# A change to a kernel

A Trainium2 kernel in raw Bass. Each change is traced through the code before it is run; then its result is given, and at the end why.

## The inputs

The reference program's inputs, by name, type and shape:

~~~text
L0_attn_X: float32 [2, 1024, 256]
L0_attn_ln_g: float32 [256]
L0_attn_ln_b: float32 [256]
L0_attn_Wq: float32 [256, 256]
L0_attn_bq: float32 [256]
L0_attn_Wk: float32 [256, 256]
L0_attn_bk: float32 [256]
L0_attn_Wv: float32 [256, 256]
L0_attn_bv: float32 [256]
L0_attn_Wo: float32 [256, 256]
L0_attn_bo: float32 [256]
L0_ffn_U: float32 [8, 256, 64]
L0_ffn_V: float32 [8, 64, 256]
L0_ffn_W1: float32 [256, 256]
L0_ffn_b1: float32 [256]
L0_ffn_W2: float32 [256, 8]
L0_ffn_b2: float32 [8]
~~~

## The kernel

This version passes the check below. Parts that the changes do not touch are left out, as marked.

~~~python
from contextlib import ExitStack
import concourse.bass as bass
from concourse import mybir
ALU = mybir.AluOpType
ACT = mybir.ActivationFunctionType
AX = mybir.AxisListType
F32 = mybir.dt.float32
F32R = mybir.dt.float32r
BF16 = mybir.dt.bfloat16
I32 = mybir.dt.int32
P = 128
HEADS = 16
DH = 16
HPG = 4
GROUPS = HEADS // HPG
VW = 32
CHUNK = 512
TPC = CHUNK // P
LN_EPS = 1e-5
MASKED = -1e30
RSQRT_MAGIC = float(0x5F3759DF)
DVE_RING, ACT_RING = 4, 3
PROBS = 3
ROWS = 3 * DH
HALF = P // 2
def max_units(chunk):
    units = []
    for t in range(chunk * TPC, (chunk + 1) * TPC):
        for k0 in range(0, (t + 1) * P, CHUNK):
            w = min(CHUNK, (t + 1) * P - k0)
            n = 2 if w <= 2 * P else 1
            units += [(t, k0, w, m, n, k0 + w == (t + 1) * P) for m in range(0, 2, n)]
    return units
def first_query(c, kt):
    return max(kt * P, c * CHUNK)
def block_of(n, chunks):
    return n // (chunks * GROUPS), n // GROUPS % chunks, n % GROUPS
def paced(items, k0, k1):
    total, at, out = sum(w for w, _ in items), 0, []
    for w, ev in items:
        out.append((k0 + (k1 - k0) * (at + w / 2) / total, ev))
        at += w
    return out
def project(b, c, ks):
    return [(0.4, ("xt", b, c, k)) for k in ks]
def finish(b, c, ks):
    ts = range(c * TPC, (c + 1) * TPC, 2)
    return ([(0.7, ("norm", b, c, k)) for k in ks] + [(1.7, ("r1", b, t)) for t in ts]
            + [(0.7, ("ln", 2, b, c, part)) for part in range(4)] + [(0.5, ("x1t", b, c, k)) for k in ks]
            + [(1.7, ("h", b, c, k)) for k in ks] + [(0.9, ("lg", b, c)), (0.1, ("weigh", b, c)), (0.9, ("alpha", b, c))])
def mixture(b, c):
    ts = range(c * TPC, (c + 1) * TPC)
    out = []
    for t in range(ts[0], ts[-1] + 3):
        out += [(1.7, ("vx", b, t))] * (t in ts) + [(0.5, ("avt", b, t - 1))] * (t - 1 in ts) + [(1.7, ("u", b, t - 2))] * (t - 2 in ts)
    out += [(0.5, ("ln", 3, b, c, 0)), (0.9, ("ln", 3, b, c, 1))]
    for i in range(2):
        out += [(0.5, ("ln", 3, b, c, 2 + i)), (0.0, ("store", b, c, i))]
    return out
def program_order(batches, chunks, parts):
    ks = range(parts)
    blocks = batches * chunks * GROUPS
    units = [max_units(c) for c in range(chunks)]
    todo = [(n, u) for n in range(blocks) for u in range(len(units[block_of(n, chunks)[1]]))]
    track = [(n, kt) for n in range(blocks) for kt in range(TPC * (block_of(n, chunks)[1] + 1))]
    begins = [track.index((n, 0)) for n in range(blocks)]
    last_kt = [TPC * (block_of(n, chunks)[1] + 1) - 1 for n in range(blocks)]
    needed = [sum(1 for m, _ in todo if m <= n) for n in range(blocks)]
    half = begins[chunks * GROUPS]
    qk1 = [(1.7, ("qk", 1, m, c, 1)) for c in range(chunks) for m in ks] + [(1.7, ("qk", 1, m, 0, 0)) for m in ks]
    ln1 = [(1.0, ("ln", 1, 1, c, part)) for c in range(chunks) for part in range(4)]
    side = paced([(1.7, ("v", 0, t)) for t in (4, 6)], 0, 2) + paced(ln1, 0.5, 5)
    side += paced([e for c in range(chunks) for e in project(1, c, ks)], 4, 6) + paced(qk1, 6, 16)
    side += paced([(1.7, ("qk", 1, m, 1, 0)) for m in ks], 17, 20)
    side += [(begins[GROUPS] + 12.0, ("load", 1, 0)), (begins[GROUPS] + 14.0, ("bo", 1, 0))]
    side += paced(finish(0, 0, ks), begins[GROUPS] + 3.5, begins[GROUPS] + 16) + paced(mixture(0, 0), begins[GROUPS] + 16, half + 0.5)
    side += paced([(1.7, ("v", 1, t)) for t in (0, 2, 4, 6)], half + 0.05, half + 5)
    side += paced(finish(0, 1, ks), half + 3.5, half + 13) + paced(mixture(0, 1), half + 13, half + 25)
    side += [(half + 14.0, ("load", 1, 1)), (half + 16.0, ("bo", 1, 1))]
    side += paced(finish(1, 0, ks), half + 25, half + 34) + paced(mixture(1, 0), half + 34, half + 47.5)
    side.sort(key=lambda e: e[0])
    order = [("load", 0, 0), ("weights", 0), ("load", 0, 1)]
    order += [("ln", 1, 0, c, part) for c in range(chunks) for part in range(4)]
# ... lines 84 to 88 left out
    def issue_max(upto):
        nonlocal issued
        while issued < min(upto, len(todo)):
            n, u = todo[issued]
            order.append(("max", n, u))
            issued += 1
            if issued in needed:
                order.append(("split", needed.index(issued)))
                due.append((issued + 2, needed.index(issued)))
            while due and issued >= due[0][0]:
                order.append(("rows", due.pop(0)[1]))
    def rows_upto(n):
        while due and due[0][1] <= n:
            order.append(("rows", due.pop(0)[1]))
    course = [(0, needed[0] + 3)] + [(begins[n] - 3.5, needed[n] + 2) for n in range(2, blocks)] + [(len(track), len(todo))]
    def target(k):
        for (k0, n0), (k1, n1) in zip(course, course[1:]):
            if k < k1:
                return n0 + (n1 - n0) * (k - k0) / (k1 - k0)
        return len(todo)
# ... lines 109 to 113 left out
                issue_max(issued + 1)
        order += [("kload", 0, g, c) for g in range(GROUPS)]
    order.append(("early", 1))
    for k in range(len(track) + 3):
        for m in range(2):
            if k < len(track):
                n, kt = track[k]
# ... lines 121 to 130 left out
            issue_max(int(target(k + (m + 1) / 2)))
            if 2 <= k < len(track) + 2 and m == 0 and track[k - 2][1] == last_kt[track[k - 2][0]]:
                order += [("drain", track[k - 2][0]), ("spread", track[k - 2][0])]
            while side and side[0][0] < k + (m + 1) / 2:
                order.append(side.pop(0)[1])
        if 0 < k <= len(track):
            order.append(("value", *track[k - 1]))
    order += [e for _, e in finish(1, chunks - 1, ks)] + [e for _, e in mixture(1, chunks - 1)]
    return order
def block_kernel(nc, x, vecs, rows, wq, wk, wv, wo, w1, w2, vt, ut, out):
    NB, S, D = x.shape
    T = S // P
    C = S // CHUNK
    KC = D // P
    E = w2.shape[1]
    ER = vt.shape[1]
    RC = ER // P
    G = GROUPS
    units = [max_units(c) for c in range(C)]
    order = program_order(NB, C, KC)
    x_v = x.rearrange("b (t p) d -> b p t d", p=P)
    out_v = out.rearrange("b (t p) d -> b p t d", p=P)
    with ExitStack() as ctx:
        def sb(name, shape, dt=F32):
            return ctx.enter_context(nc.sbuf_tensor(name, shape, dt))
        def sem(name):
            return ctx.enter_context(nc.semaphore(name))
# ... lines 158 to 164 left out
        cols = sb("cols", [P, 5, KC])
        flat = sb("flat", [P, 2 * D + E])
        ident = sb("ident", [P, P])
        ident_b = sb("ident_b", [P, P], BF16)
        mask = sb("mask", [P, P], BF16)
        x_in = sb("x_in", [P, T, D])
        x1 = sb("x1", [P, T, D])
        xt = sb("xt", [P, C, KC, CHUNK])
        qk = sb("qk", [P, 2, 2, C, KC, CHUNK])
        va = sb("va", [P, T, HEADS, DH, 2])
        stq = [sb(f"stq{g}", [P, 2, CHUNK], F32R) for g in range(G)]
        stk = [sb(f"stk{g}", [P, C, 2, CHUNK], F32R) for g in range(G)]
        pr = [sb(f"pr{i}", [P, HPG, CHUNK]) for i in range(PROBS)]
        mx = sb("mx", [P, 2, C, 2, 2, TPC])
        mhl = sb("mhl", [P, 2, 2, 2, 2, TPC], F32R)
        mrow = sb("mrow", [4 * HPG * 2, 2, P], F32R)
        av_raw = sb("av_raw", [P, 2, CHUNK])
        o_t = sb("o_t", [P, KC, 2, CHUNK])
        st6 = sb("st6", [P, 3, TPC, 6])
        mv = sb("mv", [P, 3, TPC, 2])
        nv = sb("nv", [P, 4, TPC])
        rstd = sb("rstd", [P, 3, TPC])
        lg = sb("lg", [P, C, TPC, E])
        le = sb("le", [P, C, TPC, E])
        sm = sb("sm", [P, C, TPC])
        alpha = sb("alpha", [P, C, TPC, E])
# ... lines 191 to 194 left out
        ps = ctx.enter_context(nc.psum_tensor("ps", [P, 8, CHUNK], F32))
# ... lines 196 to 198 left out
        s_w = {n: sem(f"s_w_{n}") for n in ("qk", "v", "o", "1", "2", "vt", "ut")}
# ... lines 200 to 203 left out
        s_stack_init = sem("s_stack_init")
        s_ones = sem("s_ones")
# ... lines 206 to 210 left out
        s_dve_full = sem("s_dve_full")
        s_dve_free = sem("s_dve_free")
        s_high = sem("s_high")
        s_stk = [[sem(f"s_stk{g}_{c}") for c in range(C)] for g in range(G)]
        s_stq = [sem(f"s_stq{g}") for g in range(G)]
        s_split = sem("s_split")
        s_rows = [sem(f"s_rows{i}") for i in range(2)]
        s_causal = sem("s_causal")
        s_value = sem("s_value")
        s_drain = sem("s_drain")
        s_spread = [sem(f"s_spread{i}") for i in range(2)]
        s_norm = sem("s_norm")
        s_x1 = sem("s_x1_done")
        s_logits = sem("s_logits")
        s_weighed = sem("s_weighed")
        s_y = sem("s_y")
        s_out = [sem(f"s_out{c}") for c in range(C)]
        def count(*kinds):
            return {ev: n + 1 for n, ev in enumerate(e for e in order if e[0] in kinds)}
        def count_ln(w):
            return {ev: n + 1 for n, ev in enumerate(e for e in order if e[0] == "ln" and e[1] == w and e[4] >= 2)}
        n_act = count("xt", "score", "x1t", "h", "avt")
        n_dve = count("qk", "v", "max", "rows", "r1", "lg", "vx", "u")
        n_high = count("qk")
        n_ln1, n_ln2, n_ln3 = count_ln(1), count_ln(2), count_ln(3)
        n_weigh, n_logits = count("weigh"), count("lg")
        n_split = count("split")
        n_value, n_norm = count("value"), count("norm")
        LOADS = 16 * 4
        def place(n):
            return block_of(n, C)
        def last_kt(c):
            return TPC * (c + 1) - 1
        def on_diagonal(n, kt):
            return kt >= place(n)[1] * TPC
        n_causal = {ev: n + 1 for n, ev in enumerate(e for e in order if e[0] == "value" and on_diagonal(*e[1:]))}
        dve_at, dve_before = {}, {}
        filled, at = [0] * DVE_RING, 0
        for ev in n_dve:
# ... lines 250 to 255 left out
        def act_bank(ev):
            return ps[:, DVE_RING + (n_act[ev] - 1) % ACT_RING, :]
        def dve_bank(ev):
            return ps[:, dve_at[ev], :]
        def dve_pair(ev):
            return ps[:, dve_at[ev]:dve_at[ev] + 2, :]
        def strip(i, n=ROWS):
            return slice(i * HALF, i * HALF + n)
        def probs(n, kt):
            return pr[(n_value["value", n, kt] - 1) % PROBS]
        def tile(t):
            return slice(t * P, (t + 1) * P)
        def normed(b, t):
            return x1[:, t, :] if b else pr[t // TPC][:, t % TPC // 2, t % 2 * D:(t % 2 + 1) * D]
        block = ctx.enter_context(nc.Block())
        @block.sync
        def _(sp):
            def weight(dst, src, name):
                sp.dma_start(dst, src.rearrange("(k p) n -> p k n", p=P)).then_inc(s_w[name], 16)
            for ev in order:
                kind, b = ev[:2]
# ... lines 277 to 289 left out
                if kind == "early":
                    for c in range(C):
                        sp.dma_start(x1[:, c * TPC:(c + 1) * TPC, :], x_v[b, :, c * TPC:(c + 1) * TPC, :]).then_inc(s_early[c], 16)
                    weight(w_o[:], wo, "o")
                    weight(w_1[:], w1, "1")
# ... lines 295 to 297 left out
                if kind in ("kload", "qload"):
                    _, _, g, c = ev
                    w = 1 if kind == "kload" else 0
                    sp.wait_ge(s_dve_free, n_dve["qk", b, KC - 1, c, w])
                    if kind == "kload" and b == 0 and c == 0:
                        sp.wait_ge(s_stack_init, g + 1)
                    if kind == "kload" and b:
                        sp.wait_ge(s_act_full, n_act["score", ((b - 1) * C + C - 1) * G + g, last_kt(C - 1), 1, 1])
                    if kind == "qload" and b + c:
                        n = (b * C + c - 1) * G + g
                        sp.wait_ge(s_act_full, n_act["score", n, last_kt(place(n)[1]), 1, 1])
                    done = s_stk[g][c] if kind == "kload" else s_stq[g]
                    to = stk[g][:, c] if kind == "kload" else stq[g]
                    for i in range(2):
                        head = slice((2 * g + i) * DH, (2 * g + i + 1) * DH)
                        both, one = strip(i, 2 * DH), slice(i * HALF + 2 * DH, i * HALF + ROWS)
                        if kind == "kload":
                            first, second = qk[head, 1, :, c], qk[head, 1, 0, c]
                        else:
                            high = qk[head, 0, 0, c].rearrange("p m s -> p (m s)").unsqueeze(1)
                            first, second = high.to_broadcast([DH, 2, KC * CHUNK]), qk[head, 0, 1, c]
                        sp.dma_start(to[both].bitcast(F32), first).then_inc(done, 16)
                        sp.dma_start(to[one].bitcast(F32), second).then_inc(done, 16)
                if kind == "rows":
                    n = ev[1]
                    g = place(n)[2]
                    sp.wait_ge(s_dve_free, n_dve[ev])
                    for i in range(2):
                        sp.dma_start(stq[g][i * HALF + ROWS:i * HALF + ROWS + 2].bitcast(F32),
                                     mrow[i * 4 * TPC:(i + 1) * 4 * TPC, n % 2, :].bitcast(F32)).then_inc(s_rows[n % 2], 16)
                if kind == "spread":
                    n = ev[1]
                    b, c, g = place(n)
                    sp.wait_ge(s_drain, n + 1)
                    if b + c:
                        before = divmod(b * C + c - 1, C)
                        sp.wait_ge(s_dve_full, n_dve["r1", before[0], before[1] * TPC + TPC - 2])
                    sp.dma_start(o_t[g % 2 * HALF:(g % 2 + 1) * HALF, g // 2], av_raw[:, n % 2, :]).then_inc(s_spread[n % 2], 16)
                if kind == "store":
                    _, _, c, i = ev
                    t = c * TPC + 2 * i
                    sp.wait_ge(s_y, n_ln3["ln", 3, b, c, 2 + i])
                    sp.dma_start(out_v[b, :, t:t + 2, :], x1[:, t:t + 2, :]).then_inc(s_out[c], 16)
            for c in range(C):
                sp.wait_ge(s_out[c], 16 * 2 * NB)
        @block.gpsimd
        def _(pool):
            pool.memset(ident[:], 0.0).then_inc(s_ident, 1)
            pool.wait_ge(s_ident, 1)
            pool.affine_select(out=ident[:], in_=ident[:], compare_op=ALU.not_equal, fill=1.0, base=0,
                               pattern=[[-1, P]], channel_multiplier=1).then_inc(s_ident, 1)
            for g in range(G):
                pool.memset(stk[g][:].bitcast(F32), -1.0).then_inc(s_stack_init, 1)
            pool.memset(ident_b[:], 0.0).then_inc(s_mask, 1)
            pool.memset(mask[:], 0.0).then_inc(s_mask, 1)
            pool.wait_ge(s_mask, 2)
            pool.affine_select(out=ident_b[:], in_=ident_b[:], compare_op=ALU.not_equal, fill=1.0, base=0,
                               pattern=[[-1, P]], channel_multiplier=1).then_inc(s_mask, 1)
            pool.affine_select(out=mask[:], in_=mask[:], compare_op=ALU.is_ge, fill=MASKED, base=0,
                               pattern=[[-1, P]], channel_multiplier=1).then_inc(s_mask, 1)
            pool.memset(va[:, :, :, :, 1:], 1.0).then_inc(s_ones, 1)
            for ev in order:
                kind, b = ev[:2]
                if kind == "bo":
                    c = ev[2]
                    if b + c == 0:
                        pool.wait_ge(s_flat, 16)
                    if b == 0:
                        pool.wait_ge(s_xh, n_ln1["ln", 1, 0, c, 3])
                    for t in range(c * TPC, (c + 1) * TPC):
                        if t % 2 == 0:
                            pool.wait_ge(s_x[t // 2], 16 * (b + 1))
                        pool.tensor_tensor(x_in[:, t, :], x_in[:, t, :], flat[:, D:2 * D], ALU.add).then_inc(s_bo, 1)
                if kind == "value" and ev in n_causal:
                    _, n, kt = ev
                    q0 = kt * P % CHUNK
                    blk = probs(n, kt)[:, :, q0:q0 + P]
                    pool.wait_ge(s_act_free, n_act["score", n, kt, 1, 1])
                    pool.affine_select(out=blk, in_=blk, compare_op=ALU.is_ge, fill=0.0, base=0,
                                       pattern=[[0, HPG], [1, P]], channel_multiplier=-1).then_inc(s_causal, 1)
        @block.scalar
        def _(act):
            act.wait_ge(s_cols, 16)
            nc.scalar.activation(le[:, 0, 0, 0:1], cols[:, 0, 0:1], ACT.Exp)
            for ev in order:
# ... lines 383 to 394 left out
                if kind == "qk":
                    _, _, m, c, w = ev
                    act.wait_ge(s_dve_full, n_dve[ev])
                    if b and m == 0:
                        for g in range(G):
                            act.wait_ge(s_stk[g][c] if w else s_stq[g], LOADS * (((b - 1) + 1) if w else (b - 1) * C + c + 1))
                    nc.scalar.activation(qk[:, w, 0, c, m].bitcast(F32R), dve_bank(ev),
                                         ACT.Identity, bias=cols[:, 2 + w, m:m + 1]).then_inc(s_high, 1)
                if kind == "score":
                    _, n, kt, m, i = ev
                    at0 = first_query(place(n)[1], kt) % CHUNK
                    if m == i == 0 and n_value["value", n, kt] > PROBS:
                        act.wait_ge(s_value, n_value["value", n, kt] - PROBS)
                    act.wait_ge(s_act_full, n_act[ev])
                    nc.scalar.activation(probs(n, kt)[:, 2 * i + m, at0:], act_bank(ev)[:, at0:],
                                         ACT.Exp, scale=DH ** -0.5).then_inc(s_act_free, 1)
                if kind == "drain":
                    n = ev[1]
                    act.wait_ge(s_value, n_value["value", n, last_kt(place(n)[1])])
                    if n >= 2:
                        act.wait_ge(s_spread[n % 2], 16 * (n // 2))
                    nc.scalar.activation(av_raw[:, n % 2, :], values_bank, ACT.Copy).then_inc(s_drain, 1)
                if kind == "weigh":
                    c = ev[2]
                    act.wait_ge(s_logits, n_logits["lg", b, c])
                    nc.scalar.activation(le[:, c], lg[:, c], ACT.Exp).then_inc(s_weighed, 1)
                if kind == "avt":
                    t = ev[2]
                    act.wait_ge(s_act_full, n_act[ev])
                    if t >= 2:
                        act.wait_ge(s_dve_full, n_dve["u", b, t - 2])
                    nc.scalar.activation(avt[:, t % 2, :], act_bank(ev), ACT.Copy).then_inc(s_act_free, 1)
        @block.vector
        def _(dve):
            done = [0]
            def link(ins):
                done[0] += 1
                ins.then_inc(s_dve, 1)
                dve.wait_ge(s_dve, done[0])
            def statistics(w, ts, src):
                for i, t in ts:
                    ins = nc.vector.bn_stats(st6[:, w, i, :], src(t))
                link(ins)
                for i, t in ts:
                    ins = nc.vector.bn_aggr(mv[:, w, i, :], st6[:, w, i, :])
                link(ins)
            def make_rstd(w):
                v, i, yy, t = (nv[:, n, :] for n in range(4))
                link(nc.vector.tensor_scalar(v, mv[:, w, :, 1], LN_EPS, None, ALU.add))
                link(nc.vector.tensor_scalar(i.bitcast(I32), v.bitcast(I32), 1, None, ALU.logical_shift_right))
                link(nc.vector.tensor_scalar(yy.bitcast(I32), i.bitcast(I32), -1.0, RSQRT_MAGIC, ALU.mult, ALU.add))
                for step in range(3):
                    link(nc.vector.tensor_tensor(t, yy, yy, ALU.mult))
                    link(nc.vector.scalar_tensor_tensor(i, t, -0.5, v, ALU.mult, ALU.mult))
                    dst = rstd[:, w, :] if step == 2 else yy
                    link(nc.vector.scalar_tensor_tensor(dst, i, 1.5, yy, ALU.add, ALU.mult))
            def normalize(w, ts, dst, src, done_):
                for i, t in ts:
                    ins = nc.vector.tensor_scalar(dst(t), src(t), mv[:, w, i, 0:1], rstd[:, w, i:i + 1], ALU.subtract, ALU.mult)
                ins.then_inc(done_, 1)
            def residual(t):
                return x_in[:, t, :]
            def mixed(t):
                return x1[:, t, :]
            for ev in order:
                kind, b = ev[:2]
                if kind == "ln":
# ... lines 462 to 477 left out
                    elif w == 2:
                        if part == 2 and b == 0:
                            dve.wait_ge(s_act_full, n_act["xt", 1, c, KC - 1])
                        if part == 2 and b:
                            dve.wait_ge(s_out[c], 16 * 2 * b)
                        normalize(1, ts, mixed, residual, s_x1)
                    else:
                        normalize(2, ts, mixed, mixed, s_y)
                if kind == "qk":
                    _, _, m, c, w = ev
                    if n_high[ev] == 1:
                        dve.wait_ge(s_cols, 16)
                        dve.wait_ge(s_flat, 16)
                    dve.wait_ge(s_high, n_high[ev])
                    nc.vector.scalar_tensor_tensor(
                        qk[:, w, 1, c, m].bitcast(F32R), dve_bank(ev), cols[:, 2 + w, m:m + 1],
                        qk[:, w, 0, c, m], ALU.add, ALU.subtract).then_inc(s_dve_free, 1)
                if kind == "v":
                    t = ev[2]
                    dve.wait_ge(s_dve_full, n_dve[ev])
                    if b:
                        dve.wait_ge(s_value, n_value["value", b * C * G - 1, last_kt(C - 1)])
                    nc.vector.tensor_tensor(
                        va[:, t:t + 2, :, :, 0],
                        dve_bank(ev).rearrange("p (t h d) -> p t h d", t=2, h=HEADS),
                        flat[:, 0:D].rearrange("p (h d) -> p h d", h=HEADS).unsqueeze(1).to_broadcast([P, 2, HEADS, DH]),
                        ALU.add).then_inc(s_dve_free, 1)
                if kind == "max":
                    _, n, u = ev
# ... lines 507 to 509 left out
                    if u == 0 and n >= 2:
                        dve.wait_ge(s_split, n_split["split", n - 2])
                    dst = mx[:, n % 2, k0 // CHUNK, :, m:m + heads, t % TPC]
                    src = dve_pair(ev)[:, :, 0:heads * w].rearrange("p i (m k) -> p i m k", k=w)
                    nc.vector.tensor_reduce(dst, src, AX.X, ALU.max).then_inc(s_dve_free, 1)
                    newest = n_dve[ev]
                if kind == "split":
                    n = ev[1]
                    dve.wait_ge(s_dve_free, newest)
                    whole = mx[:, n % 2, 0]
                    for part in range(place(n)[1]):
                        link(nc.vector.tensor_tensor(whole, whole, mx[:, n % 2, part + 1], ALU.max))
                    if n >= 2:
                        dve.wait_ge(s_dve_full, n_dve["rows", n - 2])
                    link(nc.vector.tensor_copy(mhl[:, n % 2, :, 0], whole))
                    nc.vector.tensor_tensor(mhl[:, n % 2, :, 1], whole, mhl[:, n % 2, :, 0].bitcast(F32),
                                            ALU.subtract).then_inc(s_split, 1)
                if kind == "rows":
                    n = ev[1]
                    dve.wait_ge(s_dve_full, n_dve[ev])
                    if n >= 2:
                        dve.wait_ge(s_rows[n % 2], 32 * (n // 2))
                    nc.vector.tensor_copy(mrow[:, n % 2, :], dve_bank(ev)[0:4 * HPG * 2, 0:P]).then_inc(s_dve_free, 1)
                if kind == "norm":
                    _, _, c, k = ev
                    for n in range((b * C + c) * G + 2 * k, (b * C + c) * G + 2 * k + 2):
                        dve.wait_ge(s_spread[n % 2], 16 * (n // 2 + 1))
                    link(nc.vector.reciprocal(o_t[:, k, 1, :], o_t[:, k, 1, :]))
                    nc.vector.tensor_tensor(o_t[:, k, 0, :], o_t[:, k, 0, :], o_t[:, k, 1, :], ALU.mult).then_inc(s_norm, 1)
                if kind == "r1":
                    t = ev[2]
                    dve.wait_ge(s_dve_full, n_dve[ev])
                    dve.wait_ge(s_bo, b * T + t + 2)
                    nc.vector.tensor_tensor(x_in[:, t:t + 2, :], dve_bank(ev).rearrange("p (t d) -> p t d", t=2),
                                            x_in[:, t:t + 2, :], ALU.add).then_inc(s_dve_free, 1)
                if kind == "lg":
                    c = ev[2]
                    dve.wait_ge(s_dve_full, n_dve[ev])
                    b2 = flat[:, 2 * D:].unsqueeze(1).to_broadcast([P, TPC, E])
                    nc.vector.tensor_tensor(lg[:, c], dve_bank(ev)[:, 0:TPC * E].rearrange("p (t e) -> p t e", t=TPC), b2,
                                            ALU.add).then_inc(s_dve_free, 1)
                    dve.wait_ge(s_dve_free, n_dve[ev])
                    link(nc.vector.tensor_reduce(sm[:, c], lg[:, c], AX.X, ALU.max))
# ... lines 553 to 576 left out
        def _(pe):
            def take_act(ev):
                if n_act[ev] > ACT_RING:
                    pe.wait_ge(s_act_free, n_act[ev] - ACT_RING)
                return act_bank(ev)
            def take_dve(ev):
                if dve_before[ev]:
                    pe.wait_ge(s_dve_free, dve_before[ev])
                return dve_bank(ev)
            def weights(name, b, n=16):
                if b == 0:
                    pe.wait_ge(s_w[name], n)
            def product(out_, lhs, rhs, n):
                for k in range(n):
                    last = nc.tensor.matmul(out_, lhs(k), rhs(k), start=(k == 0), stop=(k == n - 1))
                return last
            pe.wait_ge(s_ident, 2)
            for ev in order:
# ... lines 595 to 621 left out
                if kind == "max":
# ... lines 623 to 625 left out
                    if u == 0:
                        pe.wait_ge(s_stq[g], LOADS * (b * C + c + 1))
                        for i in range(c + 1):
                            pe.wait_ge(s_stk[g][i], LOADS * (b + 1))
                        if n == 0:
                            pe.wait_ge(s_mask, 4)
                    take_dve(ev)
                    banks = dve_pair(ev)
                    for m in range(heads):
                        for i in range(2):
                            last = nc.tensor.matmul(banks[:, i, m * w:(m + 1) * w], stq[g][strip(i), m0 + m, tile(t % TPC)],
                                                    stk[g][strip(i), k0 // CHUNK, m0 + m, 0:w], start=(m == 0),
                                                    stop=(m == heads - 1 and not diagonal))
                    if diagonal:
                        for i in range(2):
                            last = nc.tensor.matmul(banks[:, i, 0:heads * w].rearrange("p (m k) -> p m k", k=w)[:, :, w - P:],
                                                    ident_b[:], mask[:].unsqueeze(1).to_broadcast([P, heads, P]),
                                                    start=False, stop=True)
                    last.then_inc(s_dve_full, 1)
                if kind == "rows":
                    n = ev[1]
                    pe.wait_ge(s_split, n_split["split", n])
                    nc.tensor.transpose(take_dve(ev)[0:4 * HPG * 2, 0:P],
                                        mhl[:, n % 2].rearrange("p i a m t -> p (i a m t)").bitcast(F32),
                                        ident[:]).then_inc(s_dve_full, 1)
                if kind == "score":
                    _, n, kt, m, i = ev
                    b, c, g = place(n)
                    at0 = first_query(c, kt) % CHUNK
                    if i == 0:
                        if kt == 0 and m == 0:
                            if n == 0:
                                pe.wait_ge(s_stack_init, G)
                            pe.wait_ge(s_rows[n % 2], 32 * (n // 2 + 1))
                        take_act(("score", n, kt, m, 1))
                    bank = take_act(ev)
                    nc.tensor.matmul(bank[:, at0:], stk[g][strip(i, ROWS + 2), kt // TPC, m, tile(kt % TPC)],
                                     stq[g][strip(i, ROWS + 2), m, at0:],
                                     start=True, stop=True).then_inc(s_act_full, 1)
                if kind == "value":
                    _, n, kt = ev
                    b, c, g = place(n)
                    at0 = first_query(c, kt) % CHUNK
                    if ev in n_causal:
                        pe.wait_ge(s_causal, n_causal[ev])
                    else:
                        pe.wait_ge(s_act_free, n_act["score", n, kt, 1, 1])
                    if n_value[ev] == 1:
                        pe.wait_ge(s_ones, 1)
                    if g == 0:
                        pe.wait_ge(s_dve_free, n_dve["v", b, kt // 2 * 2])
# ... lines 677 to 724 left out
def kernel(**inputs):
# ... lines 726 to 730 left out
    D = x.shape[-1]
    n = D // P
    def by_pairs(v):
        return v.reshape(-1, HEADS // HPG, 2, n, DH).transpose(0, 3, 1, 2, 4).reshape(v.shape)
    def by_partition(v):
        return v.reshape(n, P).T
# ... lines 737 to 748 left out
    for name, v in ins.items():
        v = np.ascontiguousarray(v)
        arrays[f"in_{name}"] = v
        args.append(nc.dram_tensor(f"in_{name}", v.shape, mybir.dt.from_np(v.dtype), kind="ExternalInput").ap())
    out = nc.dram_tensor("out_y", x.shape, mybir.dt.from_np(x.dtype), kind="ExternalOutput").ap()
# ... lines 754 to 757 left out
~~~

## The check

Each version is built for the chip and then run in the instruction-level simulator with its race detector on. The run must end, and the outputs must be finite and agree with the reference within bounds. A version can fail by a data race, a semaphore race, a deadlock, NaN or inf, wrong values, a read of memory that it has not written, or a refusal by the build. The simulator fills memory that was never written with NaN and refuses most reads of bytes that still belong to an earlier tile. The race detector takes semaphore waits and drains, with what follows from them, as order. Queue order serves between TensorE's matmuls and transposes, except in the row-tile case below; on another engine it does not order a compute instruction's write after an earlier compute instruction's read, whatever the distance. It also counts as data races, when nothing orders them, two engines on one PSUM bank and 32-partition quadrant, reads included; two matmuls from different row tiles of one tiling mode into one bank and quadrant; and two Pool instructions in which different Q7 cores both read or both write the same 16 partitions, the cores being counted from each operand's start partition. A wait on an engine's compute instruction covers its earlier compute instructions. Most reads of SBUF or PSUM bytes last written under another tensor's name are refused, padding included.

## Change 1, to the kernel above

~~~diff
--- before.py
+++ after.py
@@ -5,7 +5,6 @@
 ACT = mybir.ActivationFunctionType
 AX = mybir.AxisListType
 F32 = mybir.dt.float32
-F32R = mybir.dt.float32r
 BF16 = mybir.dt.bfloat16
 I32 = mybir.dt.int32
 P = 128
@@ -21,8 +20,9 @@
 RSQRT_MAGIC = float(0x5F3759DF)
 DVE_RING, ACT_RING = 4, 3
 PROBS = 3
-ROWS = 3 * DH
-HALF = P // 2
+TERMS, PARTS = 6, 3
+ROWS = TERMS * DH
+RES = 3
 def max_units(chunk):
     units = []
     for t in range(chunk * TPC, (chunk + 1) * TPC):
@@ -56,6 +56,20 @@
     out += [(0.5, ("ln", 3, b, c, 0)), (0.9, ("ln", 3, b, c, 1))]
     for i in range(2):
         out += [(0.5, ("ln", 3, b, c, 2 + i)), (0.0, ("store", b, c, i))]
+    return out
+def with_parts(order):
+    out, pending, age = [], None, 0
+    for ev in order:
+        if pending and ev[0] in ("kload", "qload"):
+            out.append(pending)
+            pending = None
+        out.append(ev)
+        age += 1
+        if pending and (ev[0] == "qk" or age > 3):
+            out.append(pending)
+            pending = None
+        if ev[0] == "qk":
+            pending, age = ("part", *ev[1:]), 0
     return out
 def program_order(batches, chunks, parts):
     ks = range(parts)
@@ -114,7 +128,7 @@
                 issue_max(issued + 1)
         order += [("kload", 0, g, c) for g in range(GROUPS)]
     order.append(("early", 1))
-    for k in range(len(track) + 3):
+    for k in range(len(track) + 5):
         for m in range(2):
             if k < len(track):
                 n, kt = track[k]
@@ -131,6 +145,9 @@
             issue_max(int(target(k + (m + 1) / 2)))
             if 2 <= k < len(track) + 2 and m == 0 and track[k - 2][1] == last_kt[track[k - 2][0]]:
                 order += [("drain", track[k - 2][0]), ("spread", track[k - 2][0])]
+            for behind, half, events in ((3, 1, ("invert", "back")), (4, 1, ("repeat",))):
+                if m == half and behind <= k < len(track) + behind and track[k - behind][1] == last_kt[track[k - behind][0]]:
+                    order += [(kind, track[k - behind][0]) for kind in events]
             while side and side[0][0] < k + (m + 1) / 2:
                 order.append(side.pop(0)[1])
         if 0 < k <= len(track):
@@ -147,7 +164,7 @@
     RC = ER // P
     G = GROUPS
     units = [max_units(c) for c in range(C)]
-    order = program_order(NB, C, KC)
+    order = with_parts(program_order(NB, C, KC))
     x_v = x.rearrange("b (t p) d -> b p t d", p=P)
     out_v = out.rearrange("b (t p) d -> b p t d", p=P)
     with ExitStack() as ctx:
@@ -170,15 +187,19 @@
         x_in = sb("x_in", [P, T, D])
         x1 = sb("x1", [P, T, D])
         xt = sb("xt", [P, C, KC, CHUNK])
-        qk = sb("qk", [P, 2, 2, C, KC, CHUNK])
+        qk = sb("qk", [P, 2, C, PARTS, KC, CHUNK], BF16)
+        res = sb("res", [P, RES, CHUNK])
         va = sb("va", [P, T, HEADS, DH, 2])
-        stq = [sb(f"stq{g}", [P, 2, CHUNK], F32R) for g in range(G)]
-        stk = [sb(f"stk{g}", [P, C, 2, CHUNK], F32R) for g in range(G)]
+        stq = [sb(f"stq{g}", [P, HPG, CHUNK], BF16) for g in range(G)]
+        stk = [sb(f"stk{g}", [P, C, HPG, CHUNK], BF16) for g in range(G)]
         pr = [sb(f"pr{i}", [P, HPG, CHUNK]) for i in range(PROBS)]
         mx = sb("mx", [P, 2, C, 2, 2, TPC])
-        mhl = sb("mhl", [P, 2, 2, 2, 2, TPC], F32R)
-        mrow = sb("mrow", [4 * HPG * 2, 2, P], F32R)
+        mres = sb("mres", [P, 2, 2, TPC])
+        mhl = sb("mhl", [P, 2, PARTS, 2, 2, TPC], BF16)
+        mrow = sb("mrow", [PARTS * HPG * TPC, 2, P], BF16)
         av_raw = sb("av_raw", [P, 2, CHUNK])
+        sums = sb("sums", [P, 2, HPG * CHUNK // P])
+        srow = sb("srow", [HPG, 2, CHUNK])
         o_t = sb("o_t", [P, KC, 2, CHUNK])
         st6 = sb("st6", [P, 3, TPC, 6])
         mv = sb("mv", [P, 3, TPC, 2])
@@ -211,6 +232,8 @@
         s_dve_full = sem("s_dve_full")
         s_dve_free = sem("s_dve_free")
         s_high = sem("s_high")
+        s_mid = sem("s_mid")
+        s_low = sem("s_low")
         s_stk = [[sem(f"s_stk{g}_{c}") for c in range(C)] for g in range(G)]
         s_stq = [sem(f"s_stq{g}") for g in range(G)]
         s_split = sem("s_split")
@@ -219,6 +242,9 @@
         s_value = sem("s_value")
         s_drain = sem("s_drain")
         s_spread = [sem(f"s_spread{i}") for i in range(2)]
+        s_invert = sem("s_invert")
+        s_back = [sem(f"s_back{i}") for i in range(2)]
+        s_repeat = [sem(f"s_repeat{g}") for g in range(G)]
         s_norm = sem("s_norm")
         s_x1 = sem("s_x1_done")
         s_logits = sem("s_logits")
@@ -231,12 +257,12 @@
             return {ev: n + 1 for n, ev in enumerate(e for e in order if e[0] == "ln" and e[1] == w and e[4] >= 2)}
         n_act = count("xt", "score", "x1t", "h", "avt")
         n_dve = count("qk", "v", "max", "rows", "r1", "lg", "vx", "u")
-        n_high = count("qk")
+        n_high, n_part = count("qk"), count("part")
         n_ln1, n_ln2, n_ln3 = count_ln(1), count_ln(2), count_ln(3)
         n_weigh, n_logits = count("weigh"), count("lg")
         n_split = count("split")
         n_value, n_norm = count("value"), count("norm")
-        LOADS = 16 * 4
+        LOADS = 16 * 6
         def place(n):
             return block_of(n, C)
         def last_kt(c):
@@ -259,8 +285,8 @@
             return ps[:, dve_at[ev], :]
         def dve_pair(ev):
             return ps[:, dve_at[ev]:dve_at[ev] + 2, :]
-        def strip(i, n=ROWS):
-            return slice(i * HALF, i * HALF + n)
+        def half_of(g):
+            return slice(g % 2 * (P // 2), (g % 2 + 1) * (P // 2))
         def probs(n, kt):
             return pr[(n_value["value", n, kt] - 1) % PROBS]
         def tile(t):
@@ -298,9 +324,7 @@
                 if kind in ("kload", "qload"):
                     _, _, g, c = ev
                     w = 1 if kind == "kload" else 0
-                    sp.wait_ge(s_dve_free, n_dve["qk", b, KC - 1, c, w])
-                    if kind == "kload" and b == 0 and c == 0:
-                        sp.wait_ge(s_stack_init, g + 1)
+                    sp.wait_ge(s_low, n_part["part", b, KC - 1, c, w])
                     if kind == "kload" and b:
                         sp.wait_ge(s_act_full, n_act["score", ((b - 1) * C + C - 1) * G + g, last_kt(C - 1), 1, 1])
                     if kind == "qload" and b + c:
@@ -310,21 +334,19 @@
                     to = stk[g][:, c] if kind == "kload" else stq[g]
                     for i in range(2):
                         head = slice((2 * g + i) * DH, (2 * g + i + 1) * DH)
-                        both, one = strip(i, 2 * DH), slice(i * HALF + 2 * DH, i * HALF + ROWS)
-                        if kind == "kload":
-                            first, second = qk[head, 1, :, c], qk[head, 1, 0, c]
-                        else:
-                            high = qk[head, 0, 0, c].rearrange("p m s -> p (m s)").unsqueeze(1)
-                            first, second = high.to_broadcast([DH, 2, KC * CHUNK]), qk[head, 0, 1, c]
-                        sp.dma_start(to[both].bitcast(F32), first).then_inc(done, 16)
-                        sp.dma_start(to[one].bitcast(F32), second).then_inc(done, 16)
+                        heads = slice(2 * i, 2 * i + 2)
+                        own = qk[head, w, c].rearrange("p n m s -> p n (m s)")
+                        row = 0
+                        for part_of_q, parts_of_k in ((0, 3), (1, 2), (2, 1)):
+                            rows_ = slice(row, row + parts_of_k * DH)
+                            row = rows_.stop
+                            src = own[:, 0:parts_of_k] if w else own[:, part_of_q:part_of_q + 1].to_broadcast([DH, parts_of_k, KC * CHUNK])
+                            sp.dma_start(to[rows_, heads], src).then_inc(done, 16)
                 if kind == "rows":
                     n = ev[1]
                     g = place(n)[2]
                     sp.wait_ge(s_dve_free, n_dve[ev])
-                    for i in range(2):
-                        sp.dma_start(stq[g][i * HALF + ROWS:i * HALF + ROWS + 2].bitcast(F32),
-                                     mrow[i * 4 * TPC:(i + 1) * 4 * TPC, n % 2, :].bitcast(F32)).then_inc(s_rows[n % 2], 16)
+                    sp.dma_start(stq[g][ROWS:ROWS + PARTS], mrow[:, n % 2, :]).then_inc(s_rows[n % 2], 16)
                 if kind == "spread":
                     n = ev[1]
                     b, c, g = place(n)
@@ -332,7 +354,20 @@
                     if b + c:
                         before = divmod(b * C + c - 1, C)
                         sp.wait_ge(s_dve_full, n_dve["r1", before[0], before[1] * TPC + TPC - 2])
-                    sp.dma_start(o_t[g % 2 * HALF:(g % 2 + 1) * HALF, g // 2], av_raw[:, n % 2, :]).then_inc(s_spread[n % 2], 16)
+                    sp.dma_start(o_t[half_of(g), g // 2, 0], av_raw[0:P:2, n % 2, :]).then_inc(s_spread[n % 2], 16)
+                    sp.dma_start(sums[:, n % 2], av_raw[1:P:VW, n % 2, :]).then_inc(s_spread[n % 2], 16)
+                if kind == "back":
+                    n = ev[1]
+                    sp.wait_ge(s_invert, n + 1)
+                    if n >= 2:
+                        sp.wait_ge(s_repeat[(n - 2) % G], 16 * ((n - 2) // G + 1))
+                    sp.dma_start(srow[:, n % 2], sums[:, n % 2]).then_inc(s_back[n % 2], 16)
+                if kind == "repeat":
+                    n = ev[1]
+                    g = place(n)[2]
+                    sp.wait_ge(s_back[n % 2], 16 * (n // 2 + 1))
+                    sp.dma_start(o_t[half_of(g), g // 2, 1],
+                                 srow[:, n % 2].unsqueeze(1).to_broadcast([HPG, DH, CHUNK])).then_inc(s_repeat[g], 16)
                 if kind == "store":
                     _, _, c, i = ev
                     t = c * TPC + 2 * i
@@ -346,8 +381,6 @@
             pool.wait_ge(s_ident, 1)
             pool.affine_select(out=ident[:], in_=ident[:], compare_op=ALU.not_equal, fill=1.0, base=0,
                                pattern=[[-1, P]], channel_multiplier=1).then_inc(s_ident, 1)
-            for g in range(G):
-                pool.memset(stk[g][:].bitcast(F32), -1.0).then_inc(s_stack_init, 1)
             pool.memset(ident_b[:], 0.0).then_inc(s_mask, 1)
             pool.memset(mask[:], 0.0).then_inc(s_mask, 1)
             pool.wait_ge(s_mask, 2)
@@ -356,6 +389,10 @@
             pool.affine_select(out=mask[:], in_=mask[:], compare_op=ALU.is_ge, fill=MASKED, base=0,
                                pattern=[[-1, P]], channel_multiplier=1).then_inc(s_mask, 1)
             pool.memset(va[:, :, :, :, 1:], 1.0).then_inc(s_ones, 1)
+            pool.wait_ge(s_ones, 1)
+            for g in range(G):
+                pool.memset(stk[g][ROWS:ROWS + PARTS], -1.0).then_inc(s_stack_init, 1)
+                pool.wait_ge(s_stack_init, g + 1)
             for ev in order:
                 kind, b = ev[:2]
                 if kind == "bo":
@@ -368,6 +405,11 @@
                         if t % 2 == 0:
                             pool.wait_ge(s_x[t // 2], 16 * (b + 1))
                         pool.tensor_tensor(x_in[:, t, :], x_in[:, t, :], flat[:, D:2 * D], ALU.add).then_inc(s_bo, 1)
+                if kind == "part":
+                    _, _, m, c, w = ev
+                    pool.wait_ge(s_mid, n_part[ev])
+                    pool.tensor_tensor(qk[:, w, c, 2, m], res[:, n_part[ev] % RES], qk[:, w, c, 1, m],
+                                       ALU.subtract).then_inc(s_low, 1)
                 if kind == "value" and ev in n_causal:
                     _, n, kt = ev
                     q0 = kt * P % CHUNK
@@ -398,8 +440,12 @@
                     if b and m == 0:
                         for g in range(G):
                             act.wait_ge(s_stk[g][c] if w else s_stq[g], LOADS * (((b - 1) + 1) if w else (b - 1) * C + c + 1))
-                    nc.scalar.activation(qk[:, w, 0, c, m].bitcast(F32R), dve_bank(ev),
+                    nc.scalar.activation(qk[:, w, c, 0, m], dve_bank(ev),
                                          ACT.Identity, bias=cols[:, 2 + w, m:m + 1]).then_inc(s_high, 1)
+                if kind == "part":
+                    _, _, m, c, w = ev
+                    act.wait_ge(s_dve_free, n_dve["qk", b, m, c, w])
+                    nc.scalar.activation(qk[:, w, c, 1, m], res[:, n_part[ev] % RES], ACT.Copy).then_inc(s_mid, 1)
                 if kind == "score":
                     _, n, kt, m, i = ev
                     at0 = first_query(place(n)[1], kt) % CHUNK
@@ -412,7 +458,7 @@
                     n = ev[1]
                     act.wait_ge(s_value, n_value["value", n, last_kt(place(n)[1])])
                     if n >= 2:
-                        act.wait_ge(s_spread[n % 2], 16 * (n // 2))
+                        act.wait_ge(s_spread[n % 2], 32 * (n // 2))
                     nc.scalar.activation(av_raw[:, n % 2, :], values_bank, ACT.Copy).then_inc(s_drain, 1)
                 if kind == "weigh":
                     c = ev[2]
@@ -489,9 +535,11 @@
                         dve.wait_ge(s_cols, 16)
                         dve.wait_ge(s_flat, 16)
                     dve.wait_ge(s_high, n_high[ev])
+                    if n_high[ev] > RES:
+                        dve.wait_ge(s_low, n_high[ev] - RES)
                     nc.vector.scalar_tensor_tensor(
-                        qk[:, w, 1, c, m].bitcast(F32R), dve_bank(ev), cols[:, 2 + w, m:m + 1],
-                        qk[:, w, 0, c, m], ALU.add, ALU.subtract).then_inc(s_dve_free, 1)
+                        res[:, n_high[ev] % RES], dve_bank(ev), cols[:, 2 + w, m:m + 1],
+                        qk[:, w, c, 0, m], ALU.add, ALU.subtract).then_inc(s_dve_free, 1)
                 if kind == "v":
                     t = ev[2]
                     dve.wait_ge(s_dve_full, n_dve[ev])
@@ -521,20 +569,27 @@
                         link(nc.vector.tensor_tensor(whole, whole, mx[:, n % 2, part + 1], ALU.max))
                     if n >= 2:
                         dve.wait_ge(s_dve_full, n_dve["rows", n - 2])
-                    link(nc.vector.tensor_copy(mhl[:, n % 2, :, 0], whole))
-                    nc.vector.tensor_tensor(mhl[:, n % 2, :, 1], whole, mhl[:, n % 2, :, 0].bitcast(F32),
-                                            ALU.subtract).then_inc(s_split, 1)
+                    link(nc.vector.tensor_copy(mhl[:, n % 2, 0], whole))
+                    link(nc.vector.tensor_tensor(mres[:], whole, mhl[:, n % 2, 0], ALU.subtract))
+                    link(nc.vector.tensor_copy(mhl[:, n % 2, 1], mres[:]))
+                    nc.vector.tensor_tensor(mhl[:, n % 2, 2], mres[:], mhl[:, n % 2, 1], ALU.subtract).then_inc(s_split, 1)
                 if kind == "rows":
                     n = ev[1]
                     dve.wait_ge(s_dve_full, n_dve[ev])
                     if n >= 2:
-                        dve.wait_ge(s_rows[n % 2], 32 * (n // 2))
-                    nc.vector.tensor_copy(mrow[:, n % 2, :], dve_bank(ev)[0:4 * HPG * 2, 0:P]).then_inc(s_dve_free, 1)
+                        dve.wait_ge(s_rows[n % 2], 16 * (n // 2))
+                    nc.vector.tensor_copy(mrow[:, n % 2, :], dve_bank(ev)[0:PARTS * HPG * TPC, 0:P]).then_inc(s_dve_free, 1)
+                if kind == "invert":
+                    n = ev[1]
+                    dve.wait_ge(s_spread[n % 2], 32 * (n // 2 + 1))
+                    if n >= 2:
+                        dve.wait_ge(s_back[n % 2], 16 * (n // 2))
+                    nc.vector.reciprocal(sums[:, n % 2], sums[:, n % 2]).then_inc(s_invert, 1)
                 if kind == "norm":
                     _, _, c, k = ev
                     for n in range((b * C + c) * G + 2 * k, (b * C + c) * G + 2 * k + 2):
-                        dve.wait_ge(s_spread[n % 2], 16 * (n // 2 + 1))
-                    link(nc.vector.reciprocal(o_t[:, k, 1, :], o_t[:, k, 1, :]))
+                        dve.wait_ge(s_spread[n % 2], 32 * (n // 2 + 1))
+                        dve.wait_ge(s_repeat[n % G], 16 * (n // G + 1))
                     nc.vector.tensor_tensor(o_t[:, k, 0, :], o_t[:, k, 0, :], o_t[:, k, 1, :], ALU.mult).then_inc(s_norm, 1)
                 if kind == "r1":
                     t = ev[2]
@@ -633,8 +688,8 @@
                     banks = dve_pair(ev)
                     for m in range(heads):
                         for i in range(2):
-                            last = nc.tensor.matmul(banks[:, i, m * w:(m + 1) * w], stq[g][strip(i), m0 + m, tile(t % TPC)],
-                                                    stk[g][strip(i), k0 // CHUNK, m0 + m, 0:w], start=(m == 0),
+                            last = nc.tensor.matmul(banks[:, i, m * w:(m + 1) * w], stq[g][0:ROWS, 2 * i + m0 + m, tile(t % TPC)],
+                                                    stk[g][0:ROWS, k0 // CHUNK, 2 * i + m0 + m, 0:w], start=(m == 0),
                                                     stop=(m == heads - 1 and not diagonal))
                     if diagonal:
                         for i in range(2):
@@ -645,9 +700,8 @@
                 if kind == "rows":
                     n = ev[1]
                     pe.wait_ge(s_split, n_split["split", n])
-                    nc.tensor.transpose(take_dve(ev)[0:4 * HPG * 2, 0:P],
-                                        mhl[:, n % 2].rearrange("p i a m t -> p (i a m t)").bitcast(F32),
-                                        ident[:]).then_inc(s_dve_full, 1)
+                    nc.tensor.matmul(take_dve(ev)[0:PARTS * HPG * TPC, 0:P], mhl[:, n % 2].rearrange("p a i m t -> p (a i m t)"),
+                                     ident_b[:], start=True, stop=True).then_inc(s_dve_full, 1)
                 if kind == "score":
                     _, n, kt, m, i = ev
                     b, c, g = place(n)
@@ -656,11 +710,11 @@
                         if kt == 0 and m == 0:
                             if n == 0:
                                 pe.wait_ge(s_stack_init, G)
-                            pe.wait_ge(s_rows[n % 2], 32 * (n // 2 + 1))
+                            pe.wait_ge(s_rows[n % 2], 16 * (n // 2 + 1))
                         take_act(("score", n, kt, m, 1))
                     bank = take_act(ev)
-                    nc.tensor.matmul(bank[:, at0:], stk[g][strip(i, ROWS + 2), kt // TPC, m, tile(kt % TPC)],
-                                     stq[g][strip(i, ROWS + 2), m, at0:],
+                    nc.tensor.matmul(bank[:, at0:], stk[g][0:ROWS + PARTS, kt // TPC, 2 * i + m, tile(kt % TPC)],
+                                     stq[g][0:ROWS + PARTS, 2 * i + m, at0:],
                                      start=True, stop=True).then_inc(s_act_full, 1)
                 if kind == "value":
                     _, n, kt = ev
~~~

### Trace

1. Hunks in order.
   - Constants: F32R goes; `TERMS, PARTS = 6, 3`, ROWS=96, `RES = 3`.
   - `with_parts` adds a `part` event after each `qk`.
   - `program_order` runs to `len(track) + 5` and adds `invert`, `back` and `repeat`.
   - Buffers: qk, stq, stk, mhl and mrow become BF16; res, mres, sums and srow are new.
   - Semaphores: s_mid, s_low, s_invert, s_back and s_repeat are new. LOADS becomes 96.
   - SP: six DMAs per load, one `rows` DMA, two `spread` DMAs, plus `back` and `repeat`.
   - Pool: stk memset narrowed to partitions 96-98; `part` subtract.
   - ACT: bf16 high part, `part` copy, drain count 32.
   - DVE: residual into res, three-way split, `invert`, changed `norm`.
   - PE: K=96 max, K=99 score, `rows` as a matmul.

2. Shapes of the loads. `to[rows_, heads]` takes 48, 32 and 16 partitions of [2,512], and the sources hold 16×3, 16×2 and 16×1 runs of 1024. Row d*parts+p pairs q0 with k0,k1,k2, then q1 with k0,k1, then q2 with k0. That makes 96 rows. Two heads-pairs times three DMAs times 16 is 96, which equals LOADS.

3. Max rows. mhl flattens to 3·2·2·4=48 columns, so the matmul with ident_b writes 48 partitions by 128. The DMA moves 48·128=6144 elements into stq[96:99], which holds 3·4·512=6144. The order (a, i, m, t) fits head 2*i+m. Partitions 96-98 of stk are memset by Pool, and PE waits `s_stack_init, G` before its first score. ident_b is covered by `s_mask, 4` at the first max.

4. Does the res ring race? qk number j writes slot j%3 after `s_low, j - 3`. That increment follows Pool's read, which itself waits on ACT's s_mid for the copy of the same slot. ACT's `part` waits for `s_dve_free` of the same qk. `with_parts` places part j at the latest just after qk j+1, so the three slots suffice. SP's loads wait on s_low, and qk reuse for b=1 keeps the s_stk and s_stq waits on ACT. No race is left there.

5. Sums path data. va interleaves value and one, so even rows of av_raw are values: `av_raw[0:P:2]` gives 64 partitions h*16+d. `av_raw[1:P:VW]` gives four rows of 512 and fills sums as [128,16]. back returns them to srow [4,512], and repeat broadcasts each head over 16 partitions, matching h*16+d. DMA partition steps are on dim 0, which agrees with the Trainium skill's page on DMA.

6. New waits: can `invert` on DVE close a cycle? DVE is a strict FIFO by the Trainium skill's PSUM page, and its sequencer stops at `dve.wait_ge(s_spread[n % 2], 32 * (n // 2 + 1))`. The spread DMA itself is issued only after `sp.wait_ge(s_dve_full, n_dve["r1", before[0], before[1] * TPC + TPC - 2])` when b+c>0. Formerly DVE met s_spread only in `norm`. So for the first block of each later chunk, the position of `invert` against that r1 in the order matters.

7. Positions. T=8, so C=2, KC=2 and NB=2. Blocks 0-3 have 4 key tiles, 4-7 have 8, 8-11 have 4, 12-15 have 8. begins[4]=16, half=begins[8]=48, begins[12]=64, begins[13]=72, begins[14]=80. `finish` weighs 1.4+3.4+2.8+1.0+3.4+1.9=13.9; the second r1 lies at 1.4+1.7+0.85=3.95.
   - n=4: r1 (0,2) at 19.5+12.5·3.95/13.9=23.05; the last tile of n=4 is 23, so invert comes at k=26, m=1. r1 is earlier.
   - n=8: r1 (0,6) at 51.5+9.5·3.95/13.9=54.2, emitted at k=54, m=0. The last tile is 51, so invert is at k=54, m=1. r1 is earlier by half a step.
   - n=12: last tile 71, invert at k=74, m=1. `before` is divmod(2,2)=(1,0), so the r1 is (1, t=2), at 73+9·3.95/13.9=75.56. It is emitted at k=75, m=1. r1 is later.

8. Being later does not alone hang: PE runs ahead of DVE while banks are free. Which DVE-ring fills lie between? `course` runs from (68.5, needed[13]+2) to (76.5, needed[14]+2), 14 units in 8 steps. With n0=needed[13]+2, target(75) is n0+11.375, target(75.5) is n0+12.25 and target(76) is n0+13.125. At k=74, m=1 `issue_max` stands at n0+11, ahead of invert 12. k=75, m=0 issues one max, and m=1 issues another before the side list yields r1. Call them A and B.

9. The ring has `DVE_RING` = 4 banks, and each max takes `dve_pair`, two of them. After A and B, the next single bank in ring order belongs to A, whether A sat at 0-1, 2-3 or 1-2. The assignment lines are left out, but four bank places taken by two pairs leave no untouched bank for a ring. So PE's r1 waits `s_dve_free` up to A's count. DVE's A comes after invert 12 in its order.

10. The loop closes: DVE at invert 12 waits for spread 12; SP at spread 12 waits for r1 (1,2) in s_dve_full; PE at r1 (1,2) waits for DVE to free A; DVE is still at invert 12. Might hidden lines issue A or B sooner? The partly hidden `program_order` lines cannot be ruled on, but the printed course already keeps issued beyond needed[13] at tile 72, where block 13 begins.

11. Does any other wait release it? s_spread[0] needs 32·7=224; blocks 0,2,4,6,8,10 give 192. Only spread 12 supplies the rest. The norms of (1,0) at 73.2 and 73.7 sit before invert 12, and r1 t=0 at 74.46 too, so nothing past them substitutes for r1 t=2.

12. Remaining places: `half` is rebound in the loop, but the printed uses precede it. norm waits for s_repeat of both groups; repeats of blocks 3 and 7 are emitted before the first norm, since the side list follows them in the same half step. srow reuse waits for repeat n-2, and sums reuse for n is behind SP's back n-2 and drain order; spread n would write sums after back n-2 was issued, yet SP does not wait for s_back there. SP issues repeat n-2 after waiting s_back for n-2, and that precedes spread n in the queue, so this closes.

13. The wait cycle through invert 12 does not depend on timing: it is fixed by the order of events and the four-bank ring. Data shapes and counts hold elsewhere. The forecast is that the run stops in batch 1, chunk 1, with DVE, SP and PE waiting on each other.

Verdict before the run: it deadlocks (chance of passing: 6 in 100).

### Result

The version deadlocked.

~~~text
DeadlockException: Deadlock detected!
simulate(): machine quiescent with 21 timeline(s) still parked — deadlock:
  core 0 I-1581: parked on SemWait { wait: SyncWait { sync_type: semaphore, id: 122, ant_name: Some("s_act_full"), wait_mode: sem_ge_imm, wait_value: Some(329), wait_reg: None }, receive_overhead_ns: 8 }
  core 0 I-2840: parked on SemWait { wait: SyncWait { sync_type: semaphore, id: 147, ant_name: Some("s_spread0"), wait_mode: sem_ge_imm, wait_value: Some(224), wait_reg: None }, receive_overhead_ns: 11 }
  core 0 I-456: parked on SemWait { wait: SyncWait { sync_type: semaphore, id: 124, ant_name: Some("s_dve_full"), wait_mode: sem_ge_imm, wait_value: Some(209), wait_reg: None }, receive_overhead_ns: 0 }
  core 0 I-5515: parked on SemWait { wait: SyncWait { sync_type: semaphore, id: 125, ant_name: Some("s_dve_free"), wait_mode: sem_ge_imm, wait_value: Some(207), wait_reg: None }, receive_overhead_ns: 12 }
  core 0 I-696: parked on SemWait { wait: SyncWait { sync_type: semaphore, id: 123, ant_name: Some("s_act_free"), wait_mode: sem_ge_imm, wait_value: Some(332), wait_reg: None }, receive_overhead_ns: 35 }
[cut]
~~~

## Trying a fix

Step 10 found the cycle. Printed parks match it: `s_spread0` at 224 is `invert` 12; `s_dve_full` at 209 and `s_dve_free` at 207 fit SP and PE. The list is cut. The `sums` copy needs no r1 wait, so it must precede that wait and signal its own semaphore.

~~~diff
--- before.py
+++ after.py
@@ -243,4 +243,5 @@
         s_drain = sem("s_drain")
         s_spread = [sem(f"s_spread{i}") for i in range(2)]
+        s_sums = [sem(f"s_sums{i}") for i in range(2)]
         s_invert = sem("s_invert")
         s_back = [sem(f"s_back{i}") for i in range(2)]
@@ -352,9 +353,9 @@
                     b, c, g = place(n)
                     sp.wait_ge(s_drain, n + 1)
+                    sp.dma_start(sums[:, n % 2], av_raw[1:P:VW, n % 2, :]).then_inc(s_sums[n % 2], 16)
                     if b + c:
                         before = divmod(b * C + c - 1, C)
                         sp.wait_ge(s_dve_full, n_dve["r1", before[0], before[1] * TPC + TPC - 2])
                     sp.dma_start(o_t[half_of(g), g // 2, 0], av_raw[0:P:2, n % 2, :]).then_inc(s_spread[n % 2], 16)
-                    sp.dma_start(sums[:, n % 2], av_raw[1:P:VW, n % 2, :]).then_inc(s_spread[n % 2], 16)
                 if kind == "back":
                     n = ev[1]
@@ -459,5 +460,6 @@
                     act.wait_ge(s_value, n_value["value", n, last_kt(place(n)[1])])
                     if n >= 2:
-                        act.wait_ge(s_spread[n % 2], 32 * (n // 2))
+                        act.wait_ge(s_spread[n % 2], 16 * (n // 2))
+                        act.wait_ge(s_sums[n % 2], 16 * (n // 2))
                     nc.scalar.activation(av_raw[:, n % 2, :], values_bank, ACT.Copy).then_inc(s_drain, 1)
                 if kind == "weigh":
@@ -582,5 +584,5 @@
                 if kind == "invert":
                     n = ev[1]
-                    dve.wait_ge(s_spread[n % 2], 32 * (n // 2 + 1))
+                    dve.wait_ge(s_sums[n % 2], 16 * (n // 2 + 1))
                     if n >= 2:
                         dve.wait_ge(s_back[n % 2], 16 * (n // 2))
@@ -589,5 +591,5 @@
                     _, _, c, k = ev
                     for n in range((b * C + c) * G + 2 * k, (b * C + c) * G + 2 * k + 2):
-                        dve.wait_ge(s_spread[n % 2], 32 * (n // 2 + 1))
+                        dve.wait_ge(s_spread[n % 2], 16 * (n // 2 + 1))
                         dve.wait_ge(s_repeat[n % G], 16 * (n // G + 1))
                     nc.vector.tensor_tensor(o_t[:, k, 0, :], o_t[:, k, 0, :], o_t[:, k, 1, :], ALU.mult).then_inc(s_norm, 1)
~~~

`invert` 12 now needs only the sums copy, which SP issues before waiting for r1, so DVE can free the bank that PE wants. ACT waits for both copies before it refills `av_raw`, and `repeat` n-2 already orders the reuse of `sums`. Each count is 16 per block. The risks are two more semaphores and a wrong value or race in batch 1 that the deadlock hid; both look smaller than the chance of success. Chance of passing: 84 in 100.

The patched version passed the check.

The run confirms that the early sums copy with its own `s_sums` removes the deadlock and leaves no race or wrong value that the check finds; it was not run on a chip. The patch cures the fault. The `o_t` copy still waits for r1, and `back` and `repeat` queue behind it. "must precede that wait" is too strong: an r1 placed before `spread` 12 in the order would also do.

## Why change 1 failed

The rule is that an in-order engine must not wait for a DMA which is itself held for an event that needs this engine's later work. It comes from the code: each engine executes its waits in list order.

Before the change DVE met `s_spread` only in `norm`, which stands after the previous chunk's r1 in the order.

A chip would hang too: the Trainium skill's page on hangs names unsatisfiable semaphore waits as a cause.

The trace in hindsight. The forecast was right. Steps 7 to 10 decided it: `invert` 12 stands before r1 (1, t=2), with two maxes between.

Step 9 rested on left-out assignment lines. Its "two pairs leave no untouched bank" fails for its own case of A at 1-2: a pair is contiguous, so B likely takes 0-1 and bank 3 stays untouched. PE would then already stop at B. The wait on A remains.

The deadlock settles that no hidden line in `program_order` breaks the cycle, the doubt left open in step 10. The pass of the patched version agrees with the trace that the data shapes and counts hold elsewhere.

To carry over. When a change gives an in-order engine an earlier wait on a DMA that is itself held for another engine's event, check at every block boundary that this event precedes the new wait in the shared order, or that it needs none of the waiting engine's work after that wait, as when enough ring banks are free for it to run ahead.
